# Transformer block: rotary attention with output norms, then top-4 mixture of experts

A Trainium2 kernel in raw Bass, and a series of changes to it. Each change is traced through the code, then its result is given.

Each of the five engines has its own instruction stream, and counting semaphores order the streams. Most weights and activations are split into a rounded high part on the scalar engine and a remainder on the GpSimd or vector engine, and `product` adds three partial products in PSUM. Attention runs over eight groups of two heads with eight pairs each, software-pipelined so that scores, softmax, value weighting and output rows of neighbouring pairs overlap. The normalised attention output is added to `x`, normalised again, routed, and passed through sixteen experts in four steps each. The eight PSUM banks change role between phases, so each rewrite of a bank rests on a wait that covers its earlier readers.

## The inputs

The reference program's inputs, by name, type and shape:

~~~text
L0_attn_x: float32 [4, 256, 256]
L0_attn_wq: float32 [256, 16, 128]
L0_attn_wk: float32 [256, 16, 128]
L0_attn_wv: float32 [256, 16, 128]
L0_attn_wo: float32 [16, 128, 256]
L0_ffn_router_weight: float32 [16, 256]
L0_ffn_router_bias: float32 [16]
L0_ffn_gate_up_proj: float32 [16, 256, 512]
L0_ffn_gate_up_proj_bias: float32 [16, 512]
L0_ffn_down_proj: float32 [16, 256, 256]
L0_ffn_down_proj_bias: float32 [16, 256]
~~~

## The kernel

This version passes the check below. Parts that the changes do not touch are left out, as marked.

~~~python
from contextlib import ExitStack
import numpy as np
import concourse.bass as bass
from concourse import mybir
F32 = mybir.dt.float32
F32R = mybir.dt.float32r
ALU = mybir.AluOpType
ACT = mybir.ActivationFunctionType
AX_X = mybir.AxisListType.X
P = 128
B, T, M = 4, 256, 256
H, D = 16, 128
E, DF, TOP = 16, 256, 4
N = B * T
KM = M // P
TILES = N // P
HALF = N // 2
GROUPS = H // 2
PAIRS = 2 * B
QK_CHUNKS = 8
LEAD = 4
EPS = 1e-5
NEG = -1e30
ALPHA, LIMIT = 1.702, 7.0
SENTINEL = -3.0e38
FILL = 3.0e38
# ... lines 27 to 30 left out
def block_kernel(nc, x_d, wq_d, wk_d, wv_d, wo_d, rw_d, rb_d, gu_d, gub_d, dn_d, dnb_d,
                 rope_cos_d, rope_sin_d, mask_d, ident_d, out_d):
    ctx = ExitStack()
    with ctx:
        def sb(name, shape, dt=F32):
            return ctx.enter_context(nc.sbuf_tensor(name, shape, dt))
        def sem(name):
            return ctx.enter_context(nc.semaphore(name))
# ... lines 39 to 65 left out
        V = sb("V", [P, B, 2, 2 * D])
# ... lines 67 to 108 left out
        bank = [ctx.enter_context(nc.psum_tensor(f"bank{i}", [P, 512], F32)) for i in range(8)]
        ps_qk = bank[0:2]
        ps_s, ps_pT, ps_oT, ps_v = bank[2:6]
        ps_r = bank[6:8]
        ps_gu = [bank[0:2], bank[2:4]]
        ps_dn = [bank[4:6], bank[6:8]]
        XT_BANKS = [bank[i] for i in (2, 3, 4, 6, 0, 1, 4, 5)]
        dma_x = [sem(f"dma_x{u}") for u in range(4)]
        dma_ident = sem("dma_ident")
        dma_rope = sem("dma_rope")
        dma_mask = sem("dma_mask")
        dma_small = sem("dma_small")
        dma_qk = [sem(f"dma_qk{a}") for a in range(2)]
        dma_v = sem("dma_v")
        dma_o = [sem(f"dma_o{a}") for a in range(2)]
        dma_gu = sem("dma_gu")
        dma_dn = sem("dma_dn")
        dma_out = sem("dma_out")
        pool_const = sem("pool_const")
        pool_rstd = sem("pool_rstd")
        pool_shift = sem("pool_shift")
        pool_sin = sem("pool_sin")
        pool_qk = [sem(f"pool_qk{a}") for a in range(2)]
        pool_v = sem("pool_v")
        pool_o = [sem(f"pool_o{a}") for a in range(2)]
        pool_gu = [sem(f"pool_gu{r}") for r in range(2)]
        pool_dn = sem("pool_dn")
        pool_act = sem("pool_act")
        act_norm = sem("act_norm")
        act_x = sem("act_x")
        act_moe = sem("act_moe")
        act_xT = sem("act_xT")
        act_logits = sem("act_logits")
        act_swap = sem("act_swap")
        act_exp = sem("act_exp")
        act_pT = sem("act_pT")
        act_v = sem("act_v")
# ... lines 146 to 164 left out
        dve_small = sem("dve_small")
        dve_route = sem("dve_route")
        dve_routeT = sem("dve_routeT")
        dve_gate = sem("dve_gate")
        dve_up = sem("dve_up")
        dve_act = sem("dve_act")
        dve_moe = sem("dve_moe")
        dve_out = sem("dve_out")
        pe_xT = sem("pe_xT")
        pe_qk = sem("pe_qk")
        pe_s = sem("pe_s")
        pe_pT = sem("pe_pT")
        pe_oT = sem("pe_oT")
# ... lines 178 to 185 left out
        pe_dn = sem("pe_dn")
        def halves_first(e):
            return isinstance(e, int) and e in (0, E - 1)
        def step_rc(e, q):
            return (q % 2, q // 2) if halves_first(e) else (q // 2, q % 2)
        NORMS = ([("x", u) for u in range(4)] + [("a", 0), ("a", 1), ("b", 0), ("b", 1), ("a", 2), ("a", 3), ("b", 2), ("b", 3)]
                 + [("moe", u) for u in range(4)])
        APPLIED = [n for n in NORMS if n[0] != "a"]
        V_CHUNK = {2: (0, 2), 3: (0, 3), 6: (1, 0), 7: (1, 1)}
# ... lines 195 to 203 left out
        def _(sp):
            def load_x(u):
                sp.dma_start(x[:, 2 * u:2 * u + 2, :], x_rows[:, 2 * u:2 * u + 2, :]).then_inc(dma_x[u], 16)
            def load_qk(a, g):
                sp.dma_start(raw_qk[a][:, 0, :, :], wq_cols[2 * g + a]).then_inc(dma_qk[a], 16)
                sp.dma_start(raw_qk[a][:, 1, :, :], wk_cols[2 * g + a]).then_inc(dma_qk[a], 16)
            def load_v(g):
                sp.dma_start(raw_v[:, :, :], wv_cols[g]).then_inc(dma_v, 16)
            def load_o(a, g):
                sp.dma_start(raw_o[a][:, :], wo_d[2 * g + a]).then_inc(dma_o[a], 16)
            load_x(0)
            load_x(1)
            load_qk(0, 0)
            sp.dma_start(ident[:, :], ident_d).then_inc(dma_ident, 16)
            load_x(2)
            sp.dma_start(rope_cos[:, :], rope_cos_d).then_inc(dma_rope, 16)
            sp.dma_start(rope_sin[:, :], rope_sin_d).then_inc(dma_rope, 16)
            load_qk(1, 0)
            load_x(3)
            load_v(0)
            sp.dma_start(mask[:, :], mask_d).then_inc(dma_mask, 16)
            load_o(0, 0)
            load_o(1, 0)
            sp.dma_start(rw[:, :], rw_d).then_inc(dma_small, 16)
            sp.dma_start(rb[:, :], rb_d.rearrange("(e o) -> e o", o=1)).then_inc(dma_small, 16)
            sp.dma_start(gub_rows[:, :], gub_d.rearrange("e (r c) -> (e r) c", r=2)).then_inc(dma_small, 16)
            sp.dma_start(dnb[:, :], dnb_d).then_inc(dma_small, 16)
            with sp.Fori(1, GROUPS) as g:
                sp.wait_ge(pool_qk[0], g)
                load_qk(0, g)
                sp.wait_ge(pool_qk[1], g)
                load_qk(1, g)
                sp.wait_ge(pool_v, g)
                load_v(g)
                sp.wait_ge(pool_o[0], g)
                load_o(0, g)
                sp.wait_ge(pool_o[1], g)
                load_o(1, g)
            sp.dma_start(raw_gu[:, :, :], gu_rows[0]).then_inc(dma_gu, 16)
            sp.dma_start(raw_dn[:, :, :], dn_rows[0]).then_inc(dma_dn, 16)
            with sp.Fori(1, E) as e:
                sp.wait_ge(pool_gu[0], e)
                sp.wait_ge(pool_gu[1], e)
                sp.dma_start(raw_gu[:, :, :], gu_rows[e]).then_inc(dma_gu, 16)
                sp.wait_ge(pool_dn, e)
                sp.dma_start(raw_dn[:, :, :], dn_rows[e]).then_inc(dma_dn, 16)
            for u in range(4):
                sp.wait_ge(dve_out, u + 1)
                sp.dma_start(out_rows[:, 2 * u:2 * u + 2, :], xn[:, 2 * u:2 * u + 2, :]).then_inc(dma_out, 16)
            sp.wait_ge(dma_out, 16 * 4)
        @block.gpsimd
        def _(pool):
            pool.memset(minus_half[:, :], -0.5).then_inc(pool_const, 1)
            pool.memset(attn[:, :, :], 0.0).then_inc(pool_const, 1)
            pool.memset(logits[:, :, E:E + 8], SENTINEL).then_inc(pool_const, 1)
            pool.wait_ge(pool_const, 1)
            def power(kind, u):
                n = NORMS.index((kind, u))
                cols = slice(2 * n, 2 * n + 2)
                pool.wait_ge(dve_var, n + 1)
                pool.tensor_tensor(rstd[:, cols], var_eps[:, cols], minus_half[:, :], ALU.pow).then_inc(pool_rstd, 1)
                pool.wait_ge(pool_rstd, n + 1)
                pool.tensor_tensor(shift[:, cols], minus_mean[:, cols], rstd[:, cols], ALU.mult).then_inc(pool_shift, 1)
            def low(out, raw, high, ready, n, done):
                pool.wait_ge(ready, n)
                pool.tensor_tensor(out, raw, high.bitcast(F32), ALU.subtract).then_inc(done, 1)
            def low_qk(a, g):
                low(qk_l[a][:, :, :, :], raw_qk[a][:, :, :, :], qk_h[a][:, :, :, :], act_qk[a], g + 1, pool_qk[a])
            def low_v(g):
                low(wv_l[:, :, :], raw_v[:, :, :], wv_h[:, :, :], act_wv, g + 1, pool_v)
            def low_o(a, g):
                low(wo_l[a][:, :], raw_o[a][:, :], wo_h[a][:, :], act_wo[a], g + 1, pool_o[a])
            def times_sine(n, w):
                pool.wait_ge(act_swap, n + 1)
                v = by_sin[:, w, :].rearrange("p (b t) -> p b t", b=2)
                pool.tensor_tensor(v, v, rope_sin[:, :].unsqueeze(1).broadcast_to([P, 2, T]), ALU.mult).then_inc(pool_sin, 1)
            def slot(g, p, last):
                if not (last and p >= QK_CHUNKS - LEAD):
                    times_sine(QK_CHUNKS * g + p + LEAD, p % 2)
                if p == 1:
                    low_o(1, g)
                if not last:
                    if p == 2:
                        low_qk(0, g + 1)
                    if p == 4:
                        low_qk(1, g + 1)
                    if p == 5:
                        low_v(g + 1)
                    if p == 7:
                        low_o(0, g + 1)
            power("x", 0)
            power("x", 1)
            low_qk(0, 0)
            power("x", 2)
            low_qk(1, 0)
            power("x", 3)
            pool.wait_ge(dma_rope, 32)
            for n in range(LEAD):
                times_sine(n, n % 2)
                if n == 1:
                    low_v(0)
            low_o(0, 0)
            with pool.Fori(0, GROUPS - 1) as g:
                for p in range(PAIRS):
                    slot(g, p, False)
            for p in range(PAIRS):
                slot(GROUPS - 1, p, True)
            def gu_view(r):
                return raw_gu[:, :, :].rearrange("p k (d s) -> p k s d", s=2)[:, :, :, r * P:(r + 1) * P]
            def low_gu(r, e):
                low(gu_l[r][:, :, :, :], gu_view(r), gu_h[r][:, :, :, :], act_gu[r], e + 1, pool_gu[r])
            def low_dn(e):
                low(dn_l[:, :, :], raw_dn[:, :, :], dn_h[:, :, :], act_dn, e + 1, pool_dn)
            low_gu(0, 0)
            for kind, u in NORMS[4:12]:
                power(kind, u)
                if (kind, u) == ("a", 0):
                    low_gu(1, 0)
                if (kind, u) == ("a", 1):
                    low_dn(0)
            def low_act(e, q):
                r, c = step_rc(e, q)
                pool.wait_ge(act_act, 4 * e + q + 1)
                pool.tensor_tensor(actT_l[:, r, c * HALF:(c + 1) * HALF], act[:, q % 2, :],
                                   actT_h[:, r, c * HALF:(c + 1) * HALF].bitcast(F32),
                                   ALU.subtract).then_inc(pool_act, 1)
            def expert(e):
                low_gu(1, e)
# ... lines 332 to 342 left out
                expert(e)
            low_gu(1, E - 1)
            low_act(E - 1, 0)
            low_act(E - 1, 1)
            low_dn(E - 1)
            low_act(E - 1, 2)
            low_act(E - 1, 3)
            for u in range(4):
                power("moe", u)
        @block.scalar
        def _(sc):
            def copy(out, in_):
                return sc.activation(out, in_, ACT.Copy)
            def high_qk(a, g, free=True):
                sc.wait_ge(dma_qk[a], 32 * g + 32)
                if free:
                    sc.wait_ge(pe_qk, QK_CHUNKS * g - 2 + 2 * a)
                copy(qk_h[a][:, :, :, :], raw_qk[a][:, :, :, :]).then_inc(act_qk[a], 1)
            def high_v(g, free=True):
                sc.wait_ge(dma_v, 16 * g + 16)
                if free:
                    sc.wait_ge(pe_v, 4 * g)
                copy(wv_h[:, :, :], raw_v[:, :, :]).then_inc(act_wv, 1)
            def high_o(a, g, free=True):
                sc.wait_ge(dma_o[a], 16 * g + 16)
                if free:
                    sc.wait_ge(pe_r, PAIRS * g - (0 if a else 2))
                copy(wo_h[a][:, :], raw_o[a][:, :]).then_inc(act_wo[a], 1)
            def swap(n, w):
                sc.wait_ge(dve_cos, n + 1)
                sc.wait_ge(dve_rope, n - 1) if not (isinstance(n, int) and n < 2) else None
                copy(by_sin[0:64, w, :], ps_qk[w][64:128, :])
                copy(by_sin[64:128, w, :], ps_qk[w][0:64, :]).then_inc(act_swap, 1)
            def softmax_exp(g, p):
                k = PAIRS * g + p
                sc.wait_ge(dve_max, k + 1)
                if not (isinstance(k, int) and k < 2):
                    sc.wait_ge(pe_pT, k - 1)
                for i, (lo, hi) in enumerate([(0, P), (P, P + T)]):
                    e = sc.activation(prob[:, p % 2, lo:hi], score[:, p % 2, lo:hi], ACT.Exp,
                                      bias=row_bias[:, p % 2, i:i + 1], scale=-1.0,
                                      accum_out=row_sum[:, p % 2, i:i + 1])
                e.then_inc(act_exp, 1)
            def values(m, b, free):
                sc.wait_ge(pe_v, m + 1)
                if free is not None:
                    sc.wait_ge(pe_oT, free)
                copy(V[:, b, :, :], ps_v[:, :].rearrange("p (s c) -> p s c", s=2)).then_inc(act_v, 1)
            def oT_high(g, p):
                k = PAIRS * g + p
                sc.wait_ge(pe_oT, k + 1)
                if not (isinstance(k, int) and k < 2):
                    sc.wait_ge(pe_r, k - 1)
                copy(oT_h[:, p % 2, :], ps_oT[:, 0:T]).then_inc(act_oT, 1)
            def probT_out(g, p):
                sc.wait_ge(pe_pT, PAIRS * g + p + 1)
                copy(probT[:, :], ps_pT[:, 0:P + T]).then_inc(act_pT, 1)
            def slot(g, p, first, last):
                if not (first and p == 0):
                    oT_high(g - (p == 0), (p - 1) % PAIRS)
                if not (last and p == PAIRS - 1):
                    softmax_exp(g + (p == PAIRS - 1), (p + 1) % PAIRS)
                probT_out(g, p)
                if not (last and p >= QK_CHUNKS - LEAD):
                    swap(QK_CHUNKS * g + p + LEAD, p % 2)
                if p in V_CHUNK and not (last and V_CHUNK[p][0]):
                    dg, b = V_CHUNK[p]
                    free = None if first and not dg else PAIRS * (g + dg - 1) + 4 * (b // 2) + 2 + b % 2 + 1
                    values(4 * (g + dg) + b, b, free)
                if p == 1:
                    high_o(1, g, not first)
                if not last:
                    if p == 2:
                        high_qk(0, g + 1)
                    if p == 4:
                        high_qk(1, g + 1)
                    if p == 5:
                        high_v(g + 1)
                    if p == 7:
                        high_o(0, g + 1)
            def normalise(kind, u, out, src, each_tile=None):
                n = NORMS.index((kind, u))
                sc.wait_ge(pool_shift, n + 1)
                for i in range(2):
                    m = sc.activation(out[:, 2 * u + i, :], src[:, 2 * u + i, :], ACT.Identity,
                                      bias=shift[:, 2 * n + i:2 * n + i + 1], scale=rstd[:, 2 * n + i:2 * n + i + 1])
                    if each_tile is not None:
                        m.then_inc(each_tile, 1)
                if each_tile is None:
                    m.then_inc(act_norm, 1)
            def shift_x(u):
                n = NORMS.index(("a", u))
                sc.wait_ge(pool_shift, n + 1)
                for i in range(2):
                    m = sc.activation(x[:, 2 * u + i, :], x[:, 2 * u + i, :], ACT.Identity, bias=shift[:, 2 * n + i:2 * n + i + 1])
                m.then_inc(act_x, 1)
            def xT_high(n, bank_of):
                sc.wait_ge(pe_xT, n + 1)
                c = (n % 4) * T
                copy(xT_h[:, :, c:c + T], bank_of[:, :].rearrange("p (k t) -> p k t", k=KM)).then_inc(act_xT, 1)
            normalise("x", 0, xn, x)
            high_qk(0, 0, False)
            normalise("x", 1, xn, x)
            xT_high(0, XT_BANKS[0])
            xT_high(1, XT_BANKS[1])
            high_qk(1, 0, False)
            normalise("x", 2, xn, x)
            swap(0, 0)
            normalise("x", 3, xn, x)
            swap(1, 1)
            high_v(0, False)
            xT_high(2, XT_BANKS[2])
            swap(2, 0)
            xT_high(3, XT_BANKS[3])
            swap(3, 1)
            high_o(0, 0, False)
            values(0, 0, None)
            softmax_exp(0, 0)
            values(1, 1, None)
            for p in range(PAIRS):
                slot(0, p, True, False)
            with sc.Fori(1, GROUPS - 1) as g:
                for p in range(PAIRS):
                    slot(g, p, False, False)
            def gu_view(r):
                return raw_gu[:, :, :].rearrange("p k (d s) -> p k s d", s=2)[:, :, :, r * P:(r + 1) * P]
            def high_gu(r, e, free=True):
                sc.wait_ge(dma_gu, 16 * e + 16)
                if free:
                    sc.wait_ge(pe_gu, 3 if isinstance(e, int) and e == 1 and r == 0 else 4 * e - 2 + 2 * r)
                for k in range(KM):
                    c = copy(gu_h[r][:, k, :, :], gu_view(r)[:, k, :, :])
                c.then_inc(act_gu[r], 1)
            def high_dn(e, free=True):
                sc.wait_ge(dma_dn, 16 * e + 16)
                if free:
                    sc.wait_ge(pe_dn, 4 * e)
                copy(dn_h[:, :, :], raw_dn[:, :, :]).then_inc(act_dn, 1)
            for p in range(4):
                slot(GROUPS - 1, p, False, True)
            for p in range(4, PAIRS):
                oT_high(GROUPS - 1, p - 1)
                if p == 4:
                    softmax_exp(GROUPS - 1, p + 1)
                probT_out(GROUPS - 1, p)
                if p + 2 < PAIRS:
                    softmax_exp(GROUPS - 1, p + 2)
                if p in (4, 6):
                    high_gu((p - 4) // 2, 0, False)
                if p == 7:
                    high_dn(0, False)
            oT_high(GROUPS - 1, PAIRS - 1)
            def gelu(e, q, first):
                s = 4 * e + q
                sc.wait_ge(dve_gate, s + 1)
                if not (first and q < 2):
                    sc.wait_ge(dve_act, s - 1)
                sc.activation(glu[:, q % 2, :], gate[:, q % 2, :], ACT.Gelu_apprx_sigmoid).then_inc(act_glu, 1)
            def act_high(e, q, first):
                s = 4 * e + q
                r, c = step_rc(e, q)
                sc.wait_ge(dve_act, s + 1)
                if not first:
                    sc.wait_ge(pe_dn, 4 * (e - 1) + 2 * c + 2)
                copy(actT_h[:, r, c * HALF:(c + 1) * HALF], act[:, q % 2, :]).then_inc(act_act, 1)
            def expert(e):
                high_gu(1, e)
# ... lines 510 to 513 left out
                gelu(e, 2, False)
                act_high(e, 1, False)
                high_dn(e)
                act_high(e, 2, False)
                gelu(e, 3, False)
                act_high(e, 3, False)
            normalise("b", 0, xn, x)
            xT_high(4, XT_BANKS[4])
            normalise("b", 1, xn, x)
            xT_high(5, XT_BANKS[5])
            normalise("b", 2, xn, x)
            normalise("b", 3, xn, x)
            xT_high(6, XT_BANKS[6])
            xT_high(7, XT_BANKS[7])
            gelu(0, 0, True)
            act_high(0, 0, True)
# ... lines 530 to 536 left out
            gelu(0, 2, True)
            sc.wait_ge(dve_small, 8)
            sc.activation(expo[:, :, :], shifted[:, :, :], ACT.Exp).then_inc(act_small, 1)
            act_high(0, 2, True)
# ... lines 541 to 546 left out
                gelu(E - 1, q, False)
                act_high(E - 1, q, False)
                if q == 1:
                    high_dn(E - 1)
                shift_x(q)
            for u in range(4):
                normalise("moe", u, moe, moe, act_moe)
        @block.vector
        def _(dve):
            steps = [0]
            def chain(ins):
                steps[0] += 1
                ins.then_inc(dve_stat, 1)
                dve.wait_ge(dve_stat, steps[0])
            def row_stats(src, kind, u):
                n = NORMS.index((kind, u))
                tiles = slice(2 * u, 2 * u + 2)
# ... lines 564 to 570 left out
                dve.tensor_scalar(minus_mean[:, cols], mean_var[:, tiles, 0], -1.0, None, ALU.mult)
                dve.tensor_scalar(var_eps[:, cols], mean_var[:, tiles, 1], EPS, None, ALU.add).then_inc(dve_var, 1)
            def xT_low(n):
                dve.wait_ge(act_xT, n + 1)
                c = (n % 4) * T
                dve.tensor_tensor(xT_l[:, :, c:c + T], XT_BANKS[n][:, :].rearrange("p (k t) -> p k t", k=KM),
                                  xT_h[:, :, c:c + T].bitcast(F32), ALU.subtract).then_inc(dve_xT, 1)
            for u in range(4):
                dve.wait_ge(dma_x[u], 16)
# ... lines 580 to 583 left out
            def cosine(n, w):
                dve.wait_ge(pe_qk, n + 1)
                if not (isinstance(n, int) and n < 2):
                    dve.wait_ge(dve_rope, n - 1)
# ... lines 588 to 590 left out
            def rotate(n, w, j, free):
                dve.wait_ge(pool_sin, n + 1)
                dve.wait_ge(dve_cos, n + 1)
                if free is not None:
                    dve.wait_ge(pe_s, free)
                dve.tensor_tensor(qkT[:, w, j, :], by_cos[:, w, :], by_sin[:, w, :], ALU.add).then_inc(dve_rope, 1)
            def await_scores(g, p):
                k = PAIRS * g + p
                dve.wait_ge(pe_s, k + 1)
                if not (isinstance(k, int) and k < 2):
                    dve.wait_ge(act_exp, k - 1)
                dve.memset(row_sum[:, p % 2, :], 0.0)
            def row_max(p):
                for i, (lo, hi) in enumerate([(0, P), (P, P + T)]):
                    m = dve.tensor_tensor_reduce(score[:, p % 2, lo:hi], ps_s[:, lo:hi], mask[:, P:T] if i == 0 else mask[:, :],
                                                 -1.0 / D, FILL, ALU.add, ALU.min, row_bias[:, p % 2, i:i + 1])
                m.then_inc(dve_max, 1)
# ... lines 608 to 616 left out
            def oT_low(g, p):
                dve.wait_ge(act_oT, PAIRS * g + p + 1)
                dve.tensor_tensor(oT_l[:, p % 2, :], ps_oT[:, 0:T], oT_h[:, p % 2, :].bitcast(F32),
                                  ALU.subtract).then_inc(dve_oT, 1)
            def add_attn(g, p):
                dve.wait_ge(pe_r, PAIRS * g + p + 1)
                b = pair_batch(p)
                v = attn[:, 2 * b:2 * b + 2, :]
                dve.tensor_tensor(v, ps_r[b % 2][:, :].rearrange("p (s m) -> p s m", s=2), v, ALU.add).then_inc(dve_attn, 1)
            def slot(g, p, first, last):
                if not (last and p == PAIRS - 1):
                    await_scores(g + (p == PAIRS - 1), (p + 1) % PAIRS)
                    row_max((p + 1) % PAIRS)
                if not (first and p == 0):
                    oT_low(g - (p == 0), (p - 1) % PAIRS)
                if not (last and p > QK_CHUNKS - LEAD):
                    n, unit = QK_CHUNKS * g + p + LEAD - 1, (p + LEAD - 1) // 2
                    free = None if first and unit < 4 else PAIRS * g + 2 * unit - 6
                    rotate(n, (p + 1) % 2, unit % 4, free)
                if not (last and p >= QK_CHUNKS - LEAD):
                    cosine(QK_CHUNKS * g + p + LEAD, p % 2)
                if not (last and p == PAIRS - 1):
                    normalise_prob(g + (p == PAIRS - 1), (p + 1) % PAIRS)
                if not (first and p < 2) and pair_head((p - 2) % PAIRS):
                    add_attn(g - (p < 2), (p - 2) % PAIRS)
            dve.wait_ge(dma_rope, 32)
            for n in range(LEAD):
                cosine(n, n % 2)
                if n >= 1:
                    rotate(n - 1, (n - 1) % 2, (n - 1) // 2, None)
            xT_low(2)
            xT_low(3)
            await_scores(0, 0)
            dve.wait_ge(dma_mask, 16)
            row_max(0)
            normalise_prob(0, 0)
            dve.wait_ge(pool_const, 3)
            for p in range(PAIRS):
# ... lines 655 to 658 left out
            def attn_stats(u):
                dve.wait_ge(dve_attn, 4 * (GROUPS - 1) + u + 1)
                row_stats(attn, "a", u)
            def residual(u):
                n = NORMS.index(("a", u))
                dve.wait_ge(pool_rstd, n + 1)
                for i in range(2):
                    m = dve.scalar_tensor_tensor(out=x[:, 2 * u + i, :], in0=attn[:, 2 * u + i, :],
                                                 scalar=rstd[:, 2 * n + i:2 * n + i + 1], in1=x[:, 2 * u + i, :],
                                                 op0=ALU.mult, op1=ALU.add)
                chain(m)
                row_stats(x, "b", u)
            def small_tables():
                dve.wait_ge(pe_small, 1)
                dve.tensor_copy(gate_bias[:, :], ps_v[:, 0:2 * E])
                dve.tensor_scalar(up_bias[:, :], ps_v[:, 2 * E:4 * E], 1.0, None, ALU.add)
                dve.tensor_copy(rwT_h[:, :, :], ps_v[:, 4 * E:6 * E].rearrange("p (k e) -> p k e", k=KM)).then_inc(dve_small, 1)
                dve.wait_ge(dve_small, 1)
                dve.tensor_tensor(rwT_l[:, :, :], ps_v[:, 4 * E:6 * E].rearrange("p (k e) -> p k e", k=KM),
                                  rwT_h[:, :, :].bitcast(F32), ALU.subtract).then_inc(dve_small, 1)
            for p in range(4):
                slot(GROUPS - 1, p, False, True)
            for p in range(4, PAIRS):
                ahead = p + (1 if p == 4 else 2)
                if ahead < PAIRS:
                    await_scores(GROUPS - 1, ahead)
                    row_max(ahead)
                if p == 5:
                    small_tables()
                oT_low(GROUPS - 1, p - 1)
                if p == 4:
                    rotate(QK_CHUNKS * GROUPS - 1, 1, 3, PAIRS * GROUPS - 8)
                if p + 1 < PAIRS:
                    normalise_prob(GROUPS - 1, p + 1)
                if p == 4:
                    await_scores(GROUPS - 1, p + 2)
                    row_max(p + 2)
                if p < 6:
                    add_attn(GROUPS - 1, p - 2)
                if p in (5, 6):
                    attn_stats(p - 5)
            residual(0)
            oT_low(GROUPS - 1, PAIRS - 1)
            residual(1)
            add_attn(GROUPS - 1, PAIRS - 2)
            attn_stats(2)
            xT_low(4)
            add_attn(GROUPS - 1, PAIRS - 1)
            attn_stats(3)
            xT_low(5)
            residual(2)
            residual(3)
            def router():
                dve.wait_ge(pe_logits, 1)
                dve.tensor_copy(logits[:, :, 0:E], bank[6][:, 0:TILES * E].rearrange("p (t e) -> p t e", e=E)).then_inc(dve_small, 1)
                dve.wait_ge(dve_small, 3)
                for t in range(TILES):
                    m = dve.max(best[:, t, :], logits[:, t, 0:E])
                m.then_inc(dve_small, 1)
                dve.wait_ge(dve_small, 4)
                dve.memset(best[:, :, TOP:8], SENTINEL).then_inc(dve_small, 1)
                dve.wait_ge(dve_small, 5)
                for t in range(TILES):
                    m = dve.match_replace(marked[:, t, :], best[:, t, :], logits[:, t, :], FILL)
                m.then_inc(dve_small, 1)
                dve.wait_ge(dve_small, 6)
                dve.tensor_tensor(chosen[:, :, :], marked[:, :, 0:E], logits[:, :, 0:E], ALU.not_equal).then_inc(dve_small, 1)
                dve.tensor_tensor(shifted[:, :, :], logits[:, :, 0:E], best[:, :, 0:1].broadcast_to([P, TILES, E]),
                                  ALU.subtract).then_inc(dve_small, 1)
                dve.wait_ge(act_small, 1)
                dve.wait_ge(dve_small, 8)
                dve.tensor_tensor(weight[:, :, :], expo[:, :, :], chosen[:, :, :], ALU.mult).then_inc(dve_small, 1)
                dve.wait_ge(dve_small, 9)
                dve.tensor_reduce(wsum[:, :], weight[:, :, :], AX_X, ALU.add).then_inc(dve_small, 1)
                dve.wait_ge(dve_small, 10)
                dve.reciprocal(wrec[:, :], wsum[:, :]).then_inc(dve_small, 1)
                dve.wait_ge(dve_small, 11)
                dve.tensor_tensor(route[:, :, :], weight[:, :, :], wrec[:, :].unsqueeze(2).broadcast_to([P, TILES, E]),
                                  ALU.mult).then_inc(dve_route, 1)
            def turned_route():
                for c in range(2):
                    dve.wait_ge(pe_routeT, c + 1)
                    dve.tensor_copy(routeT[:, c * HALF:(c + 1) * HALF], bank[4 + c][0:E, :]).then_inc(dve_routeT, 1)
            def start_moe():
                for u in range(4):
                    dve.wait_ge(pe_dnb, u + 1)
                    dve.tensor_copy(moe[:, 2 * u:2 * u + 2, :], bank[4 + u][:, :].rearrange("p (s m) -> p s m", s=2)).then_inc(dve_moe, 1)
                dve.wait_ge(dve_moe, 4)
            def add_moe(e, c, batches=(0, 1)):
                for w in batches:
                    dve.wait_ge(pe_dn, 4 * e + 2 * c + w + 1)
                    if not (isinstance(e, int) and e == 0):
                        dve.wait_ge(dve_moe, 4 * e + 2 * c + w + 1)
                    for s in range(2):
                        t = 4 * c + 2 * w + s
                        m = dve.scalar_tensor_tensor(out=moe[:, t, :], in0=ps_dn[c][w][:, s * M:(s + 1) * M],
                                                     scalar=route[:, t, bass.ds(e, 1)], in1=moe[:, t, :],
                                                     op0=ALU.mult, op1=ALU.add)
                    m.then_inc(dve_moe, 1)
# ... lines 758 to 769 left out
            def gated(e, q, first):
# ... lines 771 to 773 left out
                if not (first and q < 2):
                    dve.wait_ge(pool_act, s - 1)
                dve.scalar_tensor_tensor(out=act[:, q % 2, :], in0=up[:, q % 2, :], scalar=1.0 + LIMIT,
                                         in1=glu[:, q % 2, :], op0=ALU.min, op1=ALU.mult).then_inc(dve_act, 1)
# ... lines 778 to 807 left out
                expert(e)
            for q in range(4):
                clamp(E - 1, q, False)
                gated(E - 1, q, False)
                if q < 2:
                    add_moe(E - 2, q)
            def finish(u):
                dve.wait_ge(act_x, u + 1)
                for t in (2 * u, 2 * u + 1):
                    dve.wait_ge(act_moe, t + 1)
                    m = dve.tensor_tensor(xn[:, t, :], moe[:, t, :], x[:, t, :], ALU.add)
                m.then_inc(dve_out, 1)
            for u in range(4):
                add_moe(E - 1, u // 2, [u % 2])
                dve.wait_ge(dve_moe, 4 * E + u + 1)
                row_stats(moe, "moe", u)
                if u == 1:
                    finish(0)
            for u in range(1, 4):
                finish(u)
        @block.tensor
        def _(pe):
            def product(out, pairs, first=True, last=True):
                terms = [t for lh, ll, rh, rl in pairs for t in ((lh, rh), (lh, rl), (ll, rh))]
                for i, (lhs, rhs) in enumerate(terms):
                    m = pe.matmul(out, lhs, rhs, start=first and i == 0, stop=last and i == len(terms) - 1,
                                  skip_group_check=not (first and last))
                return m
            def turn_rows(kind, u, n):
                pe.wait_ge(act_norm, APPLIED.index((kind, u)) + 1)
                for s in range(2):
                    for k in range(KM):
                        m = pe.transpose(XT_BANKS[n][:, k * T + s * P:k * T + (s + 1) * P],
                                         xn[:, 2 * u + s, k * P:(k + 1) * P], ident[:, :])
                m.then_inc(pe_xT, 1)
            def qk_chunk(n, w, a, c, group, free):
                pe.wait_ge(pool_qk[a], group + 1)
                if free:
                    pe.wait_ge(act_swap, n - 1)
                cols = slice(c * HALF, (c + 1) * HALF)
                product(ps_qk[w][:, :], [(qk_h[a][:, w, k, :], qk_l[a][:, w, k, :], xT_h[:, k, cols], xT_l[:, k, cols])
                                         for k in range(KM)]).then_inc(pe_qk, 1)
            def v_chunk(m, b, group, free):
                pe.wait_ge(pool_v, group + 1)
                if free:
                    pe.wait_ge(act_v, m)
                for s in range(2):
                    cols = slice((2 * b + s) * P, (2 * b + s + 1) * P)
                    v = product(ps_v[:, s * T:(s + 1) * T], [(xT_h[:, k, cols], xT_l[:, k, cols], wv_h[:, k, :], wv_l[:, k, :])
                                                             for k in range(KM)])
                v.then_inc(pe_v, 1)
            def scores(g, p, free):
                j, o = p // 2, (p % 2) * T
                if p % 2 == 0:
                    pe.wait_ge(dve_rope, QK_CHUNKS * g + 2 * j + 2)
                if free:
                    pe.wait_ge(dve_max, PAIRS * g + p)
                pe.matmul(ps_s[:, 0:P], qkT[:, 0, j, o:o + P], qkT[:, 1, j, o:o + P], start=True, stop=True)
                pe.matmul(ps_s[:, P:P + T], qkT[:, 0, j, o + P:o + T], qkT[:, 1, j, o:o + T],
                          start=True, stop=True).then_inc(pe_s, 1)
# ... lines 868 to 893 left out
                                first=(a == 0 and s == 0), last=(a == 1))
                m.then_inc(pe_r, 1)
            def slot(g, p, first, last):
                if not (last and p >= QK_CHUNKS - LEAD):
                    unit = (p + LEAD) // 2
                    qk_chunk(QK_CHUNKS * g + p + LEAD, p % 2, unit % 2, (unit // 2) % 2, g + (unit >= 4), True)
                early = last and p > QK_CHUNKS - LEAD
                if early and p < PAIRS - 2:
                    scores(g, p + 2, True)
                turn_prob(g, p, not (first and p == 0))
                if not (first and p == 0):
                    output_rows(g - (p == 0), (p - 1) % PAIRS, first and p != 0)
                if not early:
                    scores(g + (p >= PAIRS - 2), (p + 2) % PAIRS, True)
                if p in V_CHUNK and not (last and V_CHUNK[p][0]):
                    dg, b = V_CHUNK[p]
                    v_chunk(4 * (g + dg) + b, b, g + dg, True)
                weigh_values(g, p, not (first and p == 0))
            pe.wait_ge(dma_ident, 16)
            turn_rows("x", 0, 0)
            turn_rows("x", 1, 1)
            pe.wait_ge(pool_qk[0], 1)
            for b in range(2):
                pe.wait_ge(dve_xT, b + 1)
                cols = slice(b * T, (b + 1) * T)
                for w in range(2):
                    m = product(ps_qk[w][:, cols], [(qk_h[0][:, w, k, :], qk_l[0][:, w, k, :], xT_h[:, k, cols], xT_l[:, k, cols])
                                                    for k in range(KM)])
                    if b == 1:
                        m.then_inc(pe_qk, 1)
            turn_rows("x", 2, 2)
            qk_chunk(2, 0, 1, 0, 0, True)
            turn_rows("x", 3, 3)
            qk_chunk(3, 1, 1, 0, 0, True)
            v_chunk(0, 0, 0, False)
            scores(0, 0, False)
            v_chunk(1, 1, 0, True)
            pe.wait_ge(dve_xT, 4)
            scores(0, 1, True)
            for p in range(PAIRS):
                slot(0, p, True, False)
            with pe.Fori(1, GROUPS - 1) as g:
                for p in range(PAIRS):
                    slot(g, p, False, False)
            for p in range(PAIRS):
                slot(GROUPS - 1, p, False, True)
                if p == 4:
                    pe.wait_ge(act_v, 4 * GROUPS)
                    pe.wait_ge(dma_small, 64)
                    for s in range(2):
# ... lines 944 to 948 left out
            output_rows(GROUPS - 1, PAIRS - 1, False)
            def gate_up(e, q, free):
                r, c = step_rc(e, q)
                pe.wait_ge(pool_gu[r], e + 1)
                if free:
                    pe.wait_ge(dve_up, 4 * e + q - 1)
                cols = slice(c * HALF, (c + 1) * HALF)
                for w in range(2):
                    m = product(ps_gu[q % 2][w][:, :],
                                [(gu_h[r][:, k, w, :], gu_l[r][:, k, w, :], xT_h[:, k, cols], xT_l[:, k, cols])
                                 for k in range(KM)])
                m.then_inc(pe_gu, 1)
            def down(e, c):
                if c == 0:
                    pe.wait_ge(pool_dn, e + 1)
                if halves_first(e):
                    pe.wait_ge(pool_act, 4 * e + 2 * c + 2)
                else:
                    pe.wait_ge(pool_act, 4 * e + c + 3)
                for w in range(2):
                    pe.wait_ge(dve_moe, 4 * e + 2 * c + w + 1)
                    for s in range(2):
                        t = 4 * c + 2 * w + s
                        cols = slice(t * P, (t + 1) * P)
                        m = product(ps_dn[c][w][:, s * M:(s + 1) * M],
                                    [(actT_h[:, r, cols], actT_l[:, r, cols], dn_h[:, r, :], dn_l[:, r, :]) for r in range(2)])
                    m.then_inc(pe_dn, 1)
            def expert(e):
                for q in range(4):
                    gate_up(e, q, True)
                    if q in (1, 2):
                        down(e - 1, q - 1)
            turn_rows("b", 0, 4)
            turn_rows("b", 1, 5)
            pe.wait_ge(dve_xT, 6)
            gate_up(0, 0, False)
            pe.wait_ge(dve_small, 2)
            turn_rows("b", 2, 6)
            turn_rows("b", 3, 7)
            gate_up(0, 1, False)
            pe.wait_ge(dve_xT, 8)
            for c in range(2):
                cols = slice(c * HALF, (c + 1) * HALF)
                product(bank[6 + c][0:E, :], [(rwT_h[:, k, :], rwT_l[:, k, :], xT_h[:, k, cols], xT_l[:, k, cols])
                                              for k in range(KM)]).then_inc(pe_logitsT, 1)
            gate_up(0, 2, True)
            pe.wait_ge(act_logits, 2)
# ... lines 996 to 1024 left out
_INS = ["L0_attn_x", "L0_attn_wq", "L0_attn_wk", "L0_attn_wv", "L0_attn_wo", "L0_ffn_router_weight", "L0_ffn_router_bias",
# ... lines 1026 to 1039 left out
def kernel(**inputs):
# ... lines 1041 to 1045 left out
    for name, a in {**given, **_tables()}.items():
        arrays[f"in_{name}_dram"] = a
        args.append(nc.dram_tensor(f"in_{name}_dram", a.shape, mybir.dt.from_np(a.dtype), kind="ExternalInput").ap())
    args.append(nc.dram_tensor("out_0_dram", (B, T, M), F32, kind="ExternalOutput").ap())
# ... lines 1050 to 1053 left out
~~~

## The check

Each version is built for the chip and then run in the instruction-level simulator with its race detector on. The run must end, and the outputs must be finite and agree with the reference within bounds. A version can fail by a data race (a PSUM bank conflict among them), a semaphore race, a deadlock, NaN or inf, wrong values, a read of memory that it has not written, or a refusal by the build. The simulator fills memory that was never written with NaN and refuses most reads of bytes that still belong to an earlier tile.

## Change 1, to the kernel above

~~~diff
--- before.py
+++ after.py
@@ -112,7 +112,7 @@
         ps_r = bank[6:8]
         ps_gu = [bank[0:2], bank[2:4]]
         ps_dn = [bank[4:6], bank[6:8]]
-        XT_BANKS = [bank[i] for i in (2, 3, 4, 6, 0, 1, 4, 5)]
+        XT_BANKS = [bank[i] for i in (2, 3, 4, 6, 5, 2, 4, 5)]
         dma_x = [sem(f"dma_x{u}") for u in range(4)]
         dma_ident = sem("dma_ident")
         dma_rope = sem("dma_rope")
@@ -297,11 +297,10 @@
             power("x", 2)
             low_qk(1, 0)
             power("x", 3)
+            low_v(0)
             pool.wait_ge(dma_rope, 32)
             for n in range(LEAD):
                 times_sine(n, n % 2)
-                if n == 1:
-                    low_v(0)
             low_o(0, 0)
             with pool.Fori(0, GROUPS - 1) as g:
                 for p in range(PAIRS):
@@ -447,18 +446,18 @@
             xT_high(1, XT_BANKS[1])
             high_qk(1, 0, False)
             normalise("x", 2, xn, x)
+            high_v(0, False)
+            normalise("x", 3, xn, x)
             swap(0, 0)
-            normalise("x", 3, xn, x)
+            xT_high(2, XT_BANKS[2])
             swap(1, 1)
-            high_v(0, False)
-            xT_high(2, XT_BANKS[2])
+            values(0, 0, None)
+            xT_high(3, XT_BANKS[3])
             swap(2, 0)
-            xT_high(3, XT_BANKS[3])
             swap(3, 1)
+            values(1, 1, None)
             high_o(0, 0, False)
-            values(0, 0, None)
             softmax_exp(0, 0)
-            values(1, 1, None)
             for p in range(PAIRS):
                 slot(0, p, True, False)
             with sc.Fori(1, GROUPS - 1) as g:
@@ -644,8 +643,8 @@
                 cosine(n, n % 2)
                 if n >= 1:
                     rotate(n - 1, (n - 1) % 2, (n - 1) // 2, None)
-            xT_low(2)
-            xT_low(3)
+                    if n < 3:
+                        xT_low(n + 1)
             await_scores(0, 0)
             dve.wait_ge(dma_mask, 16)
             row_max(0)
@@ -922,12 +921,13 @@
                     if b == 1:
                         m.then_inc(pe_qk, 1)
             turn_rows("x", 2, 2)
+            v_chunk(0, 0, 0, False)
             qk_chunk(2, 0, 1, 0, 0, True)
             turn_rows("x", 3, 3)
             qk_chunk(3, 1, 1, 0, 0, True)
-            v_chunk(0, 0, 0, False)
+            v_chunk(1, 1, 0, True)
+            pe.wait_ge(dve_xT, 4)
             scores(0, 0, False)
-            v_chunk(1, 1, 0, True)
             pe.wait_ge(dve_xT, 4)
             scores(0, 1, True)
             for p in range(PAIRS):
@@ -978,14 +978,20 @@
                     gate_up(e, q, True)
                     if q in (1, 2):
                         down(e - 1, q - 1)
+            pe.wait_ge(dve_small, 2)
             turn_rows("b", 0, 4)
             turn_rows("b", 1, 5)
-            pe.wait_ge(dve_xT, 6)
-            gate_up(0, 0, False)
-            pe.wait_ge(dve_small, 2)
+            pe.wait_ge(pool_gu[0], 1)
+            for b in range(2):
+                pe.wait_ge(dve_xT, 5 + b)
+                cols = slice(b * T, (b + 1) * T)
+                for w in range(2):
+                    m = product(ps_gu[0][w][:, cols], [(gu_h[0][:, k, w, :], gu_l[0][:, k, w, :], xT_h[:, k, cols], xT_l[:, k, cols])
+                                                       for k in range(KM)])
+            m.then_inc(pe_gu, 1)
             turn_rows("b", 2, 6)
+            gate_up(0, 1, False)
             turn_rows("b", 3, 7)
-            gate_up(0, 1, False)
             pe.wait_ge(dve_xT, 8)
             for c in range(2):
                 cols = slice(c * HALF, (c + 1) * HALF)
~~~

The change moves the transposes of `turn_rows("b", 0)` and `("b", 1)` to banks 5 and 2, splits the first expert product by batch, and reorders start-up work on four engines. Two things are to be checked: whether every earlier reader of banks 5 and 2 has finished before each rewrite, and whether the start-up waits among `v_chunk`, `values`, `swap`, `xT_low` and `low_v` form no cycle.

Bank 5 is `ps_v`. PE passes `pe.wait_ge(act_v, 4 * GROUPS)` after the last `values`; `small_tables` reads the bank last and its final read raises `dve_small` to 2, which PE now awaits before `turn_rows("b", 0, 4)`. Bank 2 is `ps_s`, read by `row_max`. ACT's last `softmax_exp` awaits `dve_max` 64 ahead of `normalise("b", 1, xn, x)`, whose `act_norm` 6 PE awaits. The new transposes are read under `act_xT`, then `dve_xT`; `pe.wait_ge(dve_xT, 5 + b)` reaches 6 before `gate_up(0, 1, False)` (banks 2, 3) and `turn_rows("b", 3, 7)` (bank 5). The split product writes only banks 0 and 1.

At start-up `low_v(0)` needs `high_v(0, False)`, which ACT issues before any swap, so `v_chunk(0, 0, 0, False)` needs no swap. `values(0, 0, None)` needs that chunk; `v_chunk(1, 1, 0, True)` needs `act_v` 1. `xT_high(3, XT_BANKS[3])` needs `qk_chunk(2, 0, 1, 0, 0, True)` passed, hence `act_swap` 1. `swap(3, 1)` needs `cosine(3)`, behind `xT_low(3)`, whose `act_xT` 4 ACT has already raised. Each wait points to an earlier call, so no cycle forms.

Verdict: it passes the check.

Result: the version passed the check.

## Change 2, on top of change 1

~~~diff
--- before.py
+++ after.py
@@ -446,18 +446,18 @@
             xT_high(1, XT_BANKS[1])
             high_qk(1, 0, False)
             normalise("x", 2, xn, x)
+            swap(0, 0)
+            normalise("x", 3, xn, x)
+            swap(1, 1)
             high_v(0, False)
-            normalise("x", 3, xn, x)
-            swap(0, 0)
             xT_high(2, XT_BANKS[2])
-            swap(1, 1)
+            swap(2, 0)
+            xT_high(3, XT_BANKS[3])
+            swap(3, 1)
+            high_o(0, 0, False)
             values(0, 0, None)
-            xT_high(3, XT_BANKS[3])
-            swap(2, 0)
-            swap(3, 1)
+            softmax_exp(0, 0)
             values(1, 1, None)
-            high_o(0, 0, False)
-            softmax_exp(0, 0)
             for p in range(PAIRS):
                 slot(0, p, True, False)
             with sc.Fori(1, GROUPS - 1) as g:
@@ -486,10 +486,10 @@
                 probT_out(GROUPS - 1, p)
                 if p + 2 < PAIRS:
                     softmax_exp(GROUPS - 1, p + 2)
-                if p in (4, 6):
-                    high_gu((p - 4) // 2, 0, False)
-                if p == 7:
-                    high_dn(0, False)
+                if p in (4, 5):
+                    high_gu(p - 4, 0, False)
+                if p in (6, 7):
+                    normalise("a", p - 6, attn, attn)
             oT_high(GROUPS - 1, PAIRS - 1)
             def gelu(e, q, first):
                 s = 4 * e + q
@@ -516,9 +516,12 @@
                 act_high(e, 2, False)
                 gelu(e, 3, False)
                 act_high(e, 3, False)
+            high_dn(0, False)
             normalise("b", 0, xn, x)
+            normalise("a", 2, attn, attn)
             xT_high(4, XT_BANKS[4])
             normalise("b", 1, xn, x)
+            normalise("a", 3, attn, attn)
             xT_high(5, XT_BANKS[5])
             normalise("b", 2, xn, x)
             normalise("b", 3, xn, x)
@@ -990,8 +993,8 @@
                                                        for k in range(KM)])
             m.then_inc(pe_gu, 1)
             turn_rows("b", 2, 6)
+            turn_rows("b", 3, 7)
             gate_up(0, 1, False)
-            turn_rows("b", 3, 7)
             pe.wait_ge(dve_xT, 8)
             for c in range(2):
                 cols = slice(c * HALF, (c + 1) * HALF)
~~~

The change reorders the scalar engine's start-up, swaps `turn_rows("b", 3, 7)` with `gate_up(0, 1, False)`, shifts the first weight copies, and adds in-place `normalise("a", ...)` calls on `attn`. Two things are to be checked: whether `attn` holds what `residual` expects, ordered against those writes, and whether each `act_norm` threshold in `turn_rows` still matches the `normalise` call it stands for.

`residual` computes `attn` times `rstd` plus `x`, and `shift_x` adds `shift` later, so `attn` is expected raw. `normalise("a", p - 6, attn, attn)` replaces it at p = 6 and 7. `residual(0)` follows `oT_low` for pair 6, which awaits `act_oT` 63, raised behind the p = 6 call on ACT. The accesses are ordered, but `attn` arrives already scaled and shifted, and both are applied twice. That is a fault in values, visible only in the outputs.

Each added call also ends in `m.then_inc(act_norm, 1)`. The "x" calls make 4, the p = 6 call 5, the p = 7 call 6. `APPLIED` omits "a", so `turn_rows("b", 0, 4)` awaits 5 and starts transposing `xn` tiles 0 and 1 on the count of an `attn` write. `normalise("b", 0, xn, x)` writes those tiles and awaits only `pool_shift` 7. The transposes count in `pe_xT`, which ACT awaits only afterwards, in `xT_high(4, XT_BANKS[4])`; `dve_small` 2 comes from earlier DVE work. The write and the PE read of `xn` are unordered: a data race, met before any output exists.

Verdict: it fails with a data race.

Result: the version failed with a data race.

~~~text
RaceCondition: Single-core race (core 0)
WRITE(xn) without proper synchronization with prior op READ(xn) which is PE instruction #1633, but this WRITE is only synchronized with PE instructions through #1626.
Prior Instruction I-3085 :  PE Matmult wait:S[act_norm]>=5 out=[dt.float32@bank5_set:[[512, 128], [1, 128]]] in=[dt.float32@ident_set:[[128, 128], [1, 128]], dt.float32@xn_set:[[2048, 128], [1, 128]]] start_tensor_calc=True stop_tensor_calc=True is_transpose=True tile_size=(128, 128) tile_position=(0, 0) 
Current Instruction I-854 : ACT Activation wait:S[pool_shift]>=7 out=[dt.float32@xn_set:[[2048, 128], [1, 256]]] in=[dt.float32@x_set:[[2048, 128], [1, 256]], dt.float32@shift_set+12:[[32, 128], [1, 1]], dt.float32@rstd_set+12:[[32, 128], [1, 1]], 0] func=ActivationFunctionType.Identity 
~~~

## Change 3, to the kernel above

~~~diff
--- before.py
+++ after.py
@@ -487,10 +487,10 @@
                 probT_out(GROUPS - 1, p)
                 if p + 2 < PAIRS:
                     softmax_exp(GROUPS - 1, p + 2)
-                if p in (4, 6):
-                    high_gu((p - 4) // 2, 0, False)
-                if p == 7:
-                    high_dn(0, False)
+                if p in (4, 5):
+                    high_gu(p - 4, 0, False)
+                if p in (6, 7):
+                    normalise("a", p - 6, attn, attn)
             oT_high(GROUPS - 1, PAIRS - 1)
             def gelu(e, q, first):
                 s = 4 * e + q
@@ -517,9 +517,12 @@
                 act_high(e, 2, False)
                 gelu(e, 3, False)
                 act_high(e, 3, False)
+            high_dn(0, False)
             normalise("b", 0, xn, x)
+            normalise("a", 2, attn, attn)
             xT_high(4, XT_BANKS[4])
             normalise("b", 1, xn, x)
+            normalise("a", 3, attn, attn)
             xT_high(5, XT_BANKS[5])
             normalise("b", 2, xn, x)
             normalise("b", 3, xn, x)
~~~

The change issues `high_gu(1, 0, False)` one pair earlier, moves `high_dn(0, False)` after the expert definition, and adds four `normalise("a", ...)` calls that write `attn` in place. Two things are to be checked: whether the `act_norm` counts awaited through `APPLIED` still identify the intended `xn` tiles, and whether `residual` reads `attn` in the state its own `rstd` scaling and `shift_x` require.

`normalise` ends in `m.then_inc(act_norm, 1)` when `each_tile` is None, and the added calls pass no `each_tile`. The "x" calls bring `act_norm` to 4, `normalise("a", p - 6, attn, attn)` to 5 at p = 6 and to 6 at p = 7. `APPLIED` omits "a", so `turn_rows("b", 0, 4)` awaits 5 and `turn_rows("b", 1, 5)` awaits 6, both reached before any "b" call. PE may then transpose `xn` tiles 0 and 1 as the first norm left them. `normalise("b", 0, xn, x)` overwrites those tiles after awaiting only `pool_shift` 7. ACT's last PE waits before it, in the final `oT_high`, are `pe_oT` 64 and `pe_r` 62; the transposes raise `pe_xT`, awaited only later in `xT_high(4, XT_BANKS[4])`. Nothing orders the PE read of `xn` against this write.

`residual(0)` follows `oT_low` for pair 6, whose `act_oT` 63 is raised behind the p = 6 call. It therefore reads scaled and shifted `attn`, multiplies by `rstd` again, and `shift_x` repeats the shift. Those wrong values would show only in the outputs; the race on `xn` is met first.

Verdict: it fails with a data race.

Result: the version failed with a data race.

~~~text
RaceCondition: Single-core race (core 0)
WRITE(xn) without proper synchronization with prior op READ(xn) which is PE instruction #1633, but this WRITE is only synchronized with PE instructions through #1626.
Prior Instruction I-3083 :  PE Matmult wait:S[act_norm]>=5 out=[dt.float32@bank0_set:[[512, 128], [1, 128]]] in=[dt.float32@ident_set:[[128, 128], [1, 128]], dt.float32@xn_set:[[2048, 128], [1, 128]]] start_tensor_calc=True stop_tensor_calc=True is_transpose=True tile_size=(128, 128) tile_position=(0, 0) 
Current Instruction I-854 : ACT Activation wait:S[pool_shift]>=7 out=[dt.float32@xn_set:[[2048, 128], [1, 256]]] in=[dt.float32@x_set:[[2048, 128], [1, 256]], dt.float32@shift_set+12:[[32, 128], [1, 1]], dt.float32@rstd_set+12:[[32, 128], [1, 1]], 0] func=ActivationFunctionType.Identity 
~~~
